# A change to a kernel

A Trainium2 kernel in raw Bass. Each change is traced through the code before it is run; then its result is given, and at the end why.

## The inputs

From the reference program:

~~~python
kernel_name = 'mk_adaln_ffn_d1_seqx_r8_3888e0'
~~~

The reference program's inputs, by name, type and shape:

~~~text
x: float32 [8, 128, 256]
cond_2048: float32 [8, 256]
L0_cond_Wq: float32 [128, 128]
L0_cond_Wk: float32 [128, 128]
L0_cond_Wv: float32 [128, 128]
L0_cond_b: float32 [1]
L0_ffn_w_gate: float32 [1024, 256]
L0_ffn_w_up: float32 [1024, 256]
L0_ffn_w_down: float32 [256, 1024]
L0_ffn_ln_weight: float32 [1024]
~~~

## The kernel

This version passes the check below. Parts that the changes do not touch are left out, as marked.

~~~python
import concourse.bass as bass
from concourse import mybir
from contextlib import ExitStack
B, C, T = 8, 128, 256
NH, DH = 16, 8
I = 1024
P = 128
NHP = NH // 2
QT = T // P
SLOTS = 7
SCALE = 1.0 / DH ** 0.5
NEG = 1.0e30
EPS = 1e-5
RMS_EPS = 1e-6
QMAX = 127.0
MAGIC = 12582912.0
NP_RING = 6
def adaln_ffn_kernel(nc, x, cond, wqT, wkT, wvT, att_b, wgT, wuT, wdT, ln_w, out):
    f32 = mybir.dt.float32
    bf16 = mybir.dt.bfloat16
    ALU = mybir.AluOpType
    ACT = mybir.ActivationFunctionType
    AX = mybir.AxisListType
    k_scr = nc.dram_tensor("k_scr", (B, SLOTS, 2, DH, NHP * T), bf16).ap()
    q_scr = nc.dram_tensor("q_scr", (B, SLOTS, 2, DH, NHP * T), bf16).ap()
    ctx = ExitStack()
    with ctx:
        def sb(name, shape, dt):
            return ctx.enter_context(nc.sbuf_tensor(name, shape, dt))
        def pb(name, shape, dt):
            return ctx.enter_context(nc.psum_tensor(name, shape, dt))
        def sem(name):
            return ctx.enter_context(nc.semaphore(name))
        x_sb = sb("x_sb", [P, B, T], f32)
        mask_bc = sb("mask_bc", [P, B, T], f32)
        mask8 = sb("mask8", [B, T], f32)
        b8 = sb("b8", [B, 1], f32)
        bias_t = sb("bias_t", [B, 4, T], f32)
        bias_parts = sb("bias_parts", [B, 3, T], bf16)
        ones8 = sb("ones8", [B, 1, T], bf16)
        zeros8 = sb("zeros8", [B, 1, T], bf16)
        wqk_sb = sb("wqk_sb", [P, 2, C], f32)
        wv_sb = sb("wv_sb", [P, C], f32)
        ident_f = sb("ident_f", [P, P], f32)
        ident_b = sb("ident_b", [P, P], bf16)
        ones_f = sb("ones_f", [P, P], f32)
        qk_f = sb("qk_f", [P, 2, T], f32)
        qk_r = sb("qk_r", [P, 2, T], f32)
        parts = sb("parts", [P, 2, 2, 3, T], bf16)
        k_st = [sb(f"k_st{r}", [P, NHP, T], bf16) for r in range(3)]
        q_bd = [sb(f"q_bd{r}", [P, 2, NHP, T], bf16) for r in range(3)]
        v_pad = [sb(f"v_pad{r}", [P, QT, NH, 32], f32) for r in range(3)]
# ... lines 53 to 66 left out
        w_f = sb("w_f", [P, 3, 2048], f32)
        w_q = sb("w_q", [P, 3, 2048], bf16)
        w_junk = sb("w_junk", [P, 2048], f32)
        w_abs = sb("w_abs", [P, 3], f32)
# ... lines 71 to 73 left out
        ln_bc = sb("ln_bc", [P, I], f32)
# ... lines 75 to 84 left out
        half_neg = sb("half_neg", [P, 1], f32)
# ... lines 86 to 101 left out
        y_ps = bank[2]
        misc = bank[3]
        misc_b = misc[:, :].bitcast(bf16)
        consts_in = sem("consts_in")
        x_in = [sem(f"x_in{r}") for r in range(2)]
        w_in = sem("w_in")
        mask_in = sem("mask_in")
        const_rows = sem("const_rows")
        scr_in = [sem(f"scr_in{r}") for r in range(2)]
        stack_in = [sem(f"stack_in{r}") for r in range(3)]
        nm_in = [sem(f"nm_in{r}") for r in range(2)]
        out_done = [sem(f"out_done{r}") for r in range(2)]
        zeroed = sem("zeroed")
        v_zeroed = sem("v_zeroed")
        ident_ready = sem("ident_ready")
        bias_step = sem("bias_step")
        small_const = sem("small_const")
        abs_done = sem("abs_done")
# ... lines 120 to 123 left out
        qk_copied = sem("qk_copied")
        k_masked = sem("k_masked")
        hi_ready = sem("hi_ready")
        parts_step = sem("parts_step")
# ... lines 128 to 164 left out
        LAG = 3
        FIRST, LAST = -4, B + 1
        def has(b):
            return 0 <= b < B
        block = ctx.enter_context(nc.Block())
        @block.sync
        def _(sp):
            sp.dma_start(x_sb[:, 0, :], x[0]).then_inc(x_in[0], 16)
            sp.dma_start(wqk_sb[:, 0, :], wqT).then_inc(consts_in, 16)
            sp.dma_start(wqk_sb[:, 1, :], wkT).then_inc(consts_in, 16)
            sp.dma_start(mask8[:, :], cond).then_inc(mask_in, 16)
            sp.dma_start(b8[:, :], att_b.partition_broadcast(B)).then_inc(mask_in, 16)
            sp.dma_start(x_sb[:, 1:B, :], x[1:B].rearrange("b c t -> c b t")).then_inc(x_in[1], 16)
            sp.dma_start(mask_bc[:, :, :].rearrange("p b t -> p (b t)"),
                         cond.rearrange("b t -> (b t)").partition_broadcast(P)).then_inc(consts_in, 16)
            sp.dma_start(wv_sb[:, :], wvT).then_inc(consts_in, 16)
            sp.wait_ge(small_const, 2)
            sp.wait_ge(bias_step, 8)
            for i in range(2):
                for part in range(3):
                    sp.dma_start(k_scr[:, SLOTS - 1, i, part].rearrange("b (h t) -> b h t", t=T),
                                 bias_parts[:, part:part + 1, :].to_broadcast([B, NHP, T])).then_inc(const_rows, 16)
                for scr, r0, r1, src in ((k_scr, 3, 6, ones8), (k_scr, 6, 8, zeros8),
                                         (q_scr, 0, 3, ones8), (q_scr, 3, 8, zeros8)):
                    sp.dma_start(scr[:, SLOTS - 1, i, r0:r1].rearrange("b r (h t) -> b (r h) t", t=T),
                                 src[:, :, :].to_broadcast([B, (r1 - r0) * NHP, T])).then_inc(const_rows, 16)
            def load_stacks(b):
                sp.wait_ge(scr_in[b % 2], 96 * (b // 2 + 1))
                if b == 0:
                    sp.wait_ge(const_rows, 14 * 16)
                    sp.wait_ge(zeroed, 6)
                if b >= 3:
                    sp.wait_ge(t_ready, 16 * (b - 2))
                for i in range(2):
                    sp.dma_start(q_bd[b % 3][64 * i:64 * i + 8 * SLOTS, i].rearrange("p h t -> p (h t)"),
                                 q_scr[b, :, i]).then_inc(stack_in[b % 3], 16)
                    sp.dma_start(k_st[b % 3][64 * i:64 * i + 8 * SLOTS].rearrange("p h t -> p (h t)"),
                                 k_scr[b, :, i]).then_inc(stack_in[b % 3], 16)
            def load_max_rows(b, tau):
                g = 2 * b + tau
                sp.wait_ge(nm_rows_ready, g + 1)
                for i in range(2):
                    sp.dma_start(q_bd[b % 3][64 * i + 51:64 * i + 54, i, 4 * tau:4 * tau + 4, :],
                                 nm_rows[12 * i:12 * i + 12, g % 2, :]).then_inc(nm_in[g % 2], 16)
            def store_parts(b):
                sp.wait_ge(parts_step, 3 * (b + 1))
                for scr, side in ((q_scr, 0), (k_scr, 1)):
                    src = parts[:, b % 2, side]
                    if side == 0:
                        lots = ((0, 3, src[:, 0:1, :].to_broadcast([P, 3, T])),
                                (3, 5, src[:, 1:2, :].to_broadcast([P, 2, T])), (5, 6, src[:, 2:3, :]))
                    else:
                        lots = ((0, 3, src[:, 0:3, :]), (3, 5, src[:, 0:2, :]), (5, 6, src[:, 0:1, :]))
                    for s0, s1, rows in lots:
                        sp.dma_start(scr[b, s0:s1].rearrange("s i d (h t) -> (i d h) s t", t=T), rows)\
                          .then_inc(scr_in[b % 2], 16)
            for n in range(FIRST, LAST + 1):
                if has(n):
                    load_max_rows(n, 1)
                if has(n + 2):
                    load_stacks(n + 2)
                if has(n + 3):
                    store_parts(n + 3)
                if has(n + 1):
                    load_max_rows(n + 1, 0)
            for b in range(B):
                sp.wait_ge(o_ready, b + 1)
                sp.dma_start(out[b], o_sb[:, b % 2, :]).then_inc(out_done[b % 2], 16)
            for r in range(2):
                sp.wait_ge(out_done[r], 16 * (B // 2))
        @block.gpsimd
        def _(pool):
            pool.memset(ones8[:, :, :], 1.0).then_inc(small_const, 1)
            pool.memset(zeros8[:, :, :], 0.0).then_inc(small_const, 1)
            for r in range(3):
                pool.memset(k_st[r][:, :, :].bitcast(f32), 0.0).then_inc(zeroed, 1)
            pool.memset(ones_f[:, :], 1.0).then_inc(small_const, 1)
            pool.memset(half_neg[:, :], -0.5).then_inc(small_const, 1)
            pool.memset(ident_f[:, :], 0.0).then_inc(ident_ready, 1)
            pool.memset(ident_b[:, :], 0.0).then_inc(ident_ready, 1)
            pool.wait_ge(ident_ready, 2)
            for m in (ident_f, ident_b):
                pool.affine_select(out=m[:, :], in_=m[:, :], compare_op=ALU.not_equal, fill=1.0,
                                   base=0, pattern=[[-1, P]], channel_multiplier=1).then_inc(ident_ready, 1)
            pool.dma_start(w_f[:, 0, :].rearrange("p (a n) -> p a n", a=2),
                           wgT.rearrange("(a p) n -> p a n", p=P)).then_inc(w_in, 16)
            pool.dma_start(w_f[:, 1, :].rearrange("p (a n) -> p a n", a=2),
                           wuT.rearrange("(a p) n -> p a n", p=P)).then_inc(w_in, 16)
            pool.dma_start(w_f[:, 2, :].rearrange("p (a n) -> p a n", a=8),
                           wdT.rearrange("(a p) n -> p a n", p=P)).then_inc(w_in, 16)
            pool.dma_start(ln_bc[:, :], ln_w.partition_broadcast(P)).then_inc(w_in, 16)
            for r in range(3):
                pool.memset(v_pad[r][:, :, :, :], 0.0).then_inc(v_zeroed, 1)
            def negate_maxes(b, tau):
                g = 2 * b + tau
                m = maxes[:, b % 2, tau, :].rearrange("p (a h) -> p a h", h=4)
                part = [nm_parts[:, :, :, k, :].rearrange("p q i h -> p (q i) h") for k in range(3)]
                r = [nm_t[:, k, :].rearrange("p (a h) -> p a h", h=4) for k in range(2)]
                pool.wait_ge(s_maxed, 8 * b + 4 * tau + 4)
                if g:
                    pool.wait_ge(nmT_ready, g)
                pool.tensor_scalar(part[0], m, -1.0, 1.0, ALU.mult, ALU.mult).then_inc(nm_step, 1)
                pool.wait_ge(nm_step, 5 * g + 1)
                pool.tensor_tensor(r[0], m, part[0], ALU.add).then_inc(nm_step, 1)
                pool.wait_ge(nm_step, 5 * g + 2)
                pool.tensor_scalar(part[1], r[0], -1.0, 1.0, ALU.mult, ALU.mult).then_inc(nm_step, 1)
                pool.wait_ge(nm_step, 5 * g + 3)
                pool.tensor_tensor(r[1], r[0], part[1], ALU.add).then_inc(nm_step, 1)
                pool.wait_ge(nm_step, 5 * g + 4)
                pool.tensor_scalar(part[2], r[1], -1.0, 1.0, ALU.mult, ALU.mult).then_inc(nm_step, 1)
            def round_y(b):
                pool.wait_ge(ym_ready, b + 1)
                if b:
                    pool.wait_ge(yqT_ready, b)
                pool.tensor_scalar(y_q[:, :], y_m[:, :], 1.0, -MAGIC, ALU.mult, ALU.add).then_inc(yq_ready, 1)
            def split_parts(b):
                lot = parts[:, b % 2]
                pool.wait_ge(hi_ready, b + 1)
                if b:
                    pool.wait_ge(parts_step, 3 * b)
                pool.tensor_tensor(qk_r[:, :, :], qk_f[:, :, :], lot[:, :, 0, :], ALU.subtract).then_inc(parts_step, 1)
                pool.wait_ge(parts_step, 3 * b + 1)
                pool.tensor_scalar(lot[:, :, 1, :], qk_r[:, :, :], 1.0, 1.0, ALU.mult, ALU.mult).then_inc(parts_step, 1)
                pool.wait_ge(parts_step, 3 * b + 2)
                pool.tensor_tensor(lot[:, :, 2, :], qk_r[:, :, :], lot[:, :, 1, :], ALU.subtract)\
                    .then_inc(parts_step, 1)
            def quantize_weights(step):
                m, k = divmod(step, 3)
                if k == 0:
                    pool.wait_ge(wscale_step, 3)
                    pool.wait_ge(abs_done, 3)
                    pool.tensor_scalar(w_f[:, m, :], w_f[:, m, :], w_mean[:, m:m + 1], w_neg[:, m:m + 1], ALU.min, ALU.max)\
                        .then_inc(wq_step, 1)
                elif k == 1:
                    pool.wait_ge(wq_step, step)
                    pool.tensor_scalar(w_f[:, m, :], w_f[:, m, :], w_inv[:, m:m + 1], MAGIC, ALU.mult, ALU.add).then_inc(wq_step, 1)
                else:
                    pool.wait_ge(wq_step, step)
                    pool.tensor_scalar(w_q[:, m, :], w_f[:, m, :], 1.0, -MAGIC, ALU.mult, ALU.add).then_inc(wq_step, 1)
            weight_steps = {1: (0,), 2: (1,), 3: (2,), 4: (3,), 5: (4, 5), 6: (6, 7), 7: (8,)}
            for n in range(FIRST, LAST + 1):
                if has(n):
                    negate_maxes(n, 1)
                if has(n - 2):
                    round_y(n - 2)
                if has(n + 3):
                    split_parts(n + 3)
                if has(n + 1):
                    negate_maxes(n + 1, 0)
                for step in weight_steps.get(n, ()):
                    quantize_weights(step)
                if has(n + 4):
                    b = n + 4
                    pool.wait_ge(qk_copied, b + 1)
                    if b == 0:
                        pool.wait_ge(consts_in, 64)
                    pool.tensor_tensor(qk_f[:, 1, :], qk_f[:, 1, :], mask_bc[:, b, :], ALU.mult).then_inc(k_masked, 1)
            pool.wait_ge(w_in, 64)
            def weight_hidden(u):
                b, f = divmod(u, 2)
                pool.wait_ge(hid_done, u + 1)
                if b >= 2:
                    pool.wait_ge(hm_done, b - 1)
                pool.tensor_tensor(hw[:, b % 2, 512 * f:512 * f + 512], hid[:, b % 2, f, :],
                                   ln_bc[:, 512 * f:512 * f + 512], ALU.mult).then_inc(hw_done, 1)
            def hidden_rms(b):
                c = slice(b, b + 1)
                pool.wait_ge(sq_done, b + 1)
                pool.tensor_scalar(h_ms[:, c], h_ssq[:, c], u_sq[:, c], RMS_EPS, ALU.mult, ALU.add).then_inc(hs_pool, 1)
                pool.wait_ge(hs_pool, 4 * b + 1)
                pool.tensor_tensor(h_rs[:, c], h_ms[:, c], half_neg[:, :], ALU.pow).then_inc(hs_pool, 1)
                pool.wait_ge(hs_pool, 4 * b + 2)
                pool.tensor_scalar(h_lim[:, c], h_ms[:, c], h_rs[:, c], u_eps[:, c], ALU.mult, ALU.mult)\
                    .then_inc(hs_pool, 1)
                pool.tensor_tensor(h_kr[:, c], h_rs[:, c], u_down[:, c], ALU.mult).then_inc(hs_pool, 1)
            pool.wait_ge(scales_ready, 5)
            for b in range(B + 1):
# ... lines 342 to 348 left out
        def _(act):
            def exponentials(t):
                act.wait_ge(t_ready, t + 1)
                if t >= NP_RING:
                    act.wait_ge(pv_done, (t - NP_RING) // 2 + 1)
                act.activation(probs[:, t % NP_RING].rearrange("p i t -> p (i t)"), t_ps[t % 2][:, :],
                               ACT.Exp, scale=SCALE).then_inc(exp_done, 1)
# ... lines 356 to 363 left out
            def place_values(b):
# ... lines 365 to 371 left out
                for s in range(2):
                    act.activation(dst[:, :, s, 9 * s:9 * s + DH], vv[:, :, s, :], ACT.Copy).then_inc(v_padded, 1)
                act.wait_ge(v_padded, 2 * b + 2)
                act.sem_inc(misc_free, 1)
            def copy_max_rows(b, tau):
                g = 2 * b + tau
                act.wait_ge(nmT_ready, g + 1)
                if g >= 2:
                    act.wait_ge(nm_in[g % 2], 32 * (g // 2))
                act.activation(nm_rows[:, g % 2, :], misc_b[0:24, 0:QT * P], ACT.Copy).then_inc(nm_rows_ready, 1)
                act.wait_ge(nm_rows_ready, g + 1)
                act.sem_inc(misc_free, 1)
            def copy_y_ints(b):
                act.wait_ge(yqT_ready, b + 1)
                act.activation(ffn_x[:, :, b, :], misc_b[:, 0:T].rearrange("p (a c) -> p a c", a=QT), ACT.Copy)\
                    .then_inc(ffn_x_ready, 1)
                act.wait_ge(ffn_x_ready, b + 1)
                act.sem_inc(misc_free, 1)
            def copy_qk(b):
                act.wait_ge(qk_ready, b + 1)
                if b:
                    act.wait_ge(parts_step, 3 * b - 2)
                act.activation(qk_f[:, :, :].rearrange("p a t -> p (a t)"), misc[:, :], ACT.Copy)\
                    .then_inc(qk_copied, 1)
                act.wait_ge(qk_copied, b + 1)
                act.sem_inc(misc_free, 1)
            def high_parts(b):
                act.wait_ge(k_masked, b + 1)
                if b >= 2:
                    act.wait_ge(scr_in[b % 2], 96 * (b // 2))
                act.activation(parts[:, b % 2, :, 0, :], qk_f[:, :, :], ACT.Copy).then_inc(hi_ready, 1)
            def sum_weights():
                act.wait_ge(w_in, 64)
                for m in range(3):
                    if m:
                        act.wait_ge(abs_done, m)
                    act.activation(w_junk[:, :], w_f[:, m, :], ACT.Abs, accum_out=w_abs[:, m:m + 1])\
                        .then_inc(abs_done, 1)
            for n in range(FIRST, LAST + 1):
                if n == 0:
                    sum_weights()
                for k in range(8):
                    pair = 8 * n + k - LAG
                    ongoing = 0 <= pair < 8 * B
# ... lines 416 to 434 left out
                        copy_max_rows(n + 1, 0)
                    if ongoing:
                        exponentials(2 * pair + 1)
                    if k == 1 and has(n + 3):
                        high_parts(n + 3)
            def silu_unit(u):
                b, f = divmod(u, 2)
                act.wait_ge(gu_ready, u + 1)
                if u >= 2:
                    act.wait_ge(hid_done, u - 1)
                act.activation(silu_g[:, f, :], s_ps[:, f, 0].rearrange("p a t -> p (a t)"), ACT.Silu,
                               scale=g_scale[:, b:b + 1]).then_inc(silu_done, 1)
            def square_hidden(b):
                act.wait_ge(hid_done, 2 * b + 2)
                if b:
                    act.wait_ge(sq_done, b)
                act.activation(hid_sq[:, :], hid[:, b % 2].rearrange("p f n -> p (f n)"), ACT.Square,
                               accum_out=h_ssq[:, b:b + 1]).then_inc(sq_done, 1)
            def round_hidden(b):
                act.wait_ge(hm_done, b + 1)
                if b >= 2:
                    act.wait_ge(hT_ready, b - 1)
                act.activation(h_q[:, b % 2, :], h_m[:, b % 2, :], ACT.Copy, bias=-MAGIC).then_inc(hq_done, 1)
            def copy_hidden_t(b):
                act.wait_ge(hT_ready, b + 1)
                if b >= 2:
                    act.wait_ge(down_ready, b - 1)
                act.activation(h_T[:, b % 2].rearrange("p a t -> p (a t)"), t_ps[b % 2][:, :].bitcast(bf16), ACT.Copy)\
                    .then_inc(hT_copied, 1)
# ... lines 464 to 474 left out
                    copy_hidden_t(b - 3)
        @block.vector
        def _(dve):
            for r in range(3):
                dve.memset(q_bd[r][:, :, :, :].rearrange("p i h t -> p (i h t)").bitcast(f32), 0.0)\
                   .then_inc(zeroed, 1)
            dve.wait_ge(mask_in, 32)
            dve.tensor_scalar(bias_t[:, 0, :], mask8[:, :], 1.0, NEG, ALU.subtract, ALU.mult).then_inc(bias_step, 1)
            dve.wait_ge(bias_step, 1)
            dve.scalar_tensor_tensor(out=bias_t[:, 1, :], in0=mask8[:, :], scalar=b8[:, 0:1], in1=bias_t[:, 0, :],
                                     op0=ALU.mult, op1=ALU.add).then_inc(bias_step, 1)
            dve.wait_ge(bias_step, 2)
            dve.tensor_scalar(bias_t[:, 0, :], bias_t[:, 1, :], 1.0 / SCALE, None, ALU.mult).then_inc(bias_step, 1)
            dve.wait_ge(bias_step, 3)
            dve.tensor_copy(bias_parts[:, 0, :], bias_t[:, 0, :]).then_inc(bias_step, 1)
            dve.wait_ge(bias_step, 4)
            dve.tensor_tensor(bias_t[:, 2, :], bias_t[:, 0, :], bias_parts[:, 0, :], ALU.subtract).then_inc(bias_step, 1)
            dve.wait_ge(bias_step, 5)
            dve.tensor_copy(bias_parts[:, 1, :], bias_t[:, 2, :]).then_inc(bias_step, 1)
            dve.wait_ge(bias_step, 6)
            dve.tensor_tensor(bias_t[:, 3, :], bias_t[:, 2, :], bias_parts[:, 1, :], ALU.subtract).then_inc(bias_step, 1)
            dve.wait_ge(bias_step, 7)
            dve.tensor_copy(bias_parts[:, 2, :], bias_t[:, 3, :]).then_inc(bias_step, 1)
            dve.wait_ge(v_zeroed, 3)
            for r in range(3):
                ones_at = v_pad[r][:, :, :, :].rearrange("p k (a s) n -> p (k a) s n", s=2)
                for s in range(2):
                    dve.memset(ones_at[:, :, s, 9 * s + DH:9 * s + DH + 1], 1.0).then_inc(small_const, 1)
            def mean_weights():
                dve.wait_ge(wsum_ready, 1)
                dve.tensor_scalar(w_mean[:, :], misc[:, 0:3], 1.0 / (I * T), EPS, ALU.mult, ALU.max)\
                   .then_inc(wscale_step, 1)
                dve.wait_ge(wscale_step, 1)
                dve.sem_inc(misc_free, 1)
                dve.reciprocal(w_inv[:, :], w_mean[:, :]).then_inc(wscale_step, 1)
                dve.tensor_scalar(w_neg[:, :], w_mean[:, :], -1.0, None, ALU.mult).then_inc(wscale_step, 1)
            for n in range(FIRST, LAST + 1):
                for k in range(8):
                    if n == 0 and k == 6:
                        mean_weights()
                    if k == 6 and has(n - 1):
                        b = n - 1
# ... lines 517 to 520 left out
                        for s in range(2):
                            dve.reciprocal(y_rec[:, :, :, s], y4[:, :, :, 9 * s + DH]).then_inc(yn_step, 1)
                        dve.wait_ge(yn_step, 4 * b + 2)
                        yo = y_n[:, :, :].rearrange("p q (t j s d) -> p (q t) j s d", j=4, s=2, d=DH)
                        for s in range(2):
                            dve.tensor_tensor(yo[:, :, :, s, :], y4[:, :, :, 9 * s:9 * s + DH],
                                              y_rec[:, :, :, s:s + 1].to_broadcast([P, 4, 4, DH]),
                                              ALU.mult).then_inc(yn_step, 1)
                        dve.wait_ge(yn_step, 4 * b + 4)
                        dve.sem_inc(misc_free, 1)
                    if k == 0 and has(n - 2):
# ... lines 532 to 536 left out
                        dve.tensor_scalar(y_step[:, b:b + 1], y_amax[:, b:b + 1], EPS, 1.0 / QMAX,
                                          ALU.max, ALU.mult).then_inc(yq_scale, 1)
                        dve.wait_ge(yq_scale, 3 * b + 2)
                        dve.reciprocal(y_qs[:, b:b + 1], y_step[:, b:b + 1]).then_inc(yq_scale, 1)
# ... lines 541 to 567 left out
            def hidden_maximum(b):
                dve.wait_ge(hw_done, 2 * b + 2)
                dve.tensor_reduce(h_amax[:, b:b + 1], hw[:, b % 2, :], AX.X, ALU.max, apply_absolute_value=True)\
                   .then_inc(amax_done, 1)
# ... lines 572 to 590 left out
            def add_residual(b):
# ... lines 592 to 595 left out
                dve.scalar_tensor_tensor(out=o_sb[:, b % 2, :], in0=bank[2 + b % 2][:, 0:T], scalar=h_os[:, b:b + 1],
                                         in1=x_sb[:, b, :], op0=ALU.mult, op1=ALU.add).then_inc(o_ready, 1)
            for b in range(B + 4):
                if b < B:
# ... lines 600 to 613 left out
        def _(pe):
            held = [0]
            def take_misc():
                if held[0]:
                    pe.wait_ge(misc_free, held[0])
                held[0] += 1
            def add_weight_sums():
                take_misc()
                pe.wait_ge(small_const, 4)
                pe.wait_ge(abs_done, 3)
                pe.matmul(misc[:, 0:3], ones_f[:, :], w_abs[:, :], start=True, stop=True).then_inc(wsum_ready, 1)
            def project_qk(b):
                take_misc()
                pe.wait_ge(x_in[min(b, 1)], 16)
                if b == 0:
                    pe.wait_ge(consts_in, 64)
                for side in range(2):
                    last = pe.matmul(misc[:, side * T:side * T + T], wqk_sb[:, side, :], x_sb[:, b, :],
                                     start=True, stop=True)
                last.then_inc(qk_ready, 1)
            def project_v(b):
                take_misc()
                for kt in range(QT):
                    last = pe.matmul(misc[:, kt * C:kt * C + C], x_sb[:, b, kt * P:kt * P + P], wv_sb[:, :],
                                     start=True, stop=True)
                last.then_inc(v_ready, 1)
# ... lines 640 to 654 left out
            def scores_t(pair, e):
# ... lines 656 to 664 left out
                pe.matmul(t_ps[t % 2][:, :].rearrange("p (i t) -> p i t", i=2), k_st[b % 3][:, hp, kt * P:kt * P + P],
                          q_bd[b % 3][:, :, hp, :], start=True, stop=True).then_inc(t_ready, 1)
            def values(pair):
                b, w = divmod(pair, 8)
                v, kt = divmod(w, 2)
                tau, s = divmod(v, 2)
                pe.wait_ge(exp_done, 2 * pair + 2)
                if w == 0:
                    pe.wait_ge(v_padded, 2 * b + 2)
                    pe.wait_ge(small_const, 10)
                    if b:
                        pe.wait_ge(y_raw_ready, b)
                for e in range(2):
# ... lines 678 to 684 left out
            def transpose_maxes(b, tau):
                g = 2 * b + tau
                take_misc()
                pe.wait_ge(ident_ready, 4)
                pe.wait_ge(nm_step, 5 * g + 5)
                for qt in range(QT):
                    last = pe.transpose(misc_b[0:24, qt * P:qt * P + P],
                                        nm_parts[:, qt].rearrange("p i k h -> p (i k h)"), ident_b[:, :])
                last.then_inc(nmT_ready, 1)
            def y_to_positions(b):
                take_misc()
                pe.wait_ge(y_raw_ready, b + 1)
                for qt in range(QT):
                    for tau in range(2):
                        a = 2 * qt + tau
                        last = pe.transpose(misc[:, a * P:a * P + P], y_raw[:, tau, qt * P:qt * P + P], ident_f[:, :])
                last.then_inc(yT_ready, 1)
            def y_to_channels(b):
                take_misc()
                pe.wait_ge(yn_step, 4 * b + 4)
                for qt in range(QT):
                    last = pe.transpose(misc[:, qt * P:qt * P + P], y_n[:, qt, :], ident_f[:, :])
                last.then_inc(ync_ready, 1)
            def y_ints_to_positions(b):
                take_misc()
                pe.wait_ge(yq_ready, b + 1)
                for tt in range(QT):
                    last = pe.transpose(misc_b[:, tt * P:tt * P + P], y_q[:, tt * P:tt * P + P], ident_b[:, :])
                last.then_inc(yqT_ready, 1)
            for n in range(FIRST, LAST + 1):
                for k in range(8):
# ... lines 716 to 730 left out
                        project_v(n + 1)
                    if k == 6 and has(n - 1):
                        y_to_positions(n - 1)
                    if k == 6 and n == 0:
                        add_weight_sums()
                    if k == 7 and has(n + 1):
                        transpose_maxes(n + 1, 0)
# ... lines 738 to 743 left out
            def gate_and_up(u):
                b, f = divmod(u, 2)
                if u == 0:
                    pe.wait_ge(wq_step, 9)
                    pe.wait_ge(ffn_x_ready, B)
                    pe.wait_ge(s_maxed, 8 * B)
                if u >= 2:
                    pe.wait_ge(hid_done, u - 1)
                for m in range(2):
                    for a in range(QT):
                        last = pe.matmul(s_ps[:, f, m].rearrange("p a t -> p (a t)"), ffn_x[:, a, b, :],
                                         w_q[:, m, a * I + 512 * f:a * I + 512 * f + 512],
                                         start=(a == 0), stop=(a == QT - 1))
                last.then_inc(gu_ready, 1)
            def transpose_hidden(b):
                pe.wait_ge(hq_done, b + 1)
                if b >= 2:
                    pe.wait_ge(hT_copied, b - 1)
                dst = t_ps[b % 2][:, :].bitcast(bf16)
                for c in range(8):
                    last = pe.transpose(dst[:, c * P:c * P + P], h_q[:, b % 2, c * P:c * P + P], ident_b[:, :])
                last.then_inc(hT_ready, 1)
# ... lines 766 to 779 left out
                    gate_and_up(2 * b + 1)
                if has(b - 2):
                    transpose_hidden(b - 2)
_INS = ["x", "cond", "wqT", "wkT", "wvT", "att_b", "wgT", "wuT", "wdT", "ln_w"]
def kernel(x, cond_2048, L0_cond_Wq, L0_cond_Wk, L0_cond_Wv, L0_cond_b, L0_ffn_w_gate, L0_ffn_w_up,
           L0_ffn_w_down, L0_ffn_ln_weight):
    import numpy as np
    import concourse.bacc as bacc
    from concourse.bass_utils import run_bass_kernel_spmd as run
    def by_row_order(w):
        w = np.asarray(w).reshape(2, 2, 2, 2, DH, C)
        return np.ascontiguousarray(w.transpose(5, 1, 4, 0, 3, 2).reshape(C, C))
    def t(w):
        return np.ascontiguousarray(np.asarray(w).T)
    given = [np.ascontiguousarray(x), np.ascontiguousarray(cond_2048), by_row_order(L0_cond_Wq),
             by_row_order(L0_cond_Wk), t(L0_cond_Wv), np.ascontiguousarray(L0_cond_b), t(L0_ffn_w_gate),
             t(L0_ffn_w_up), t(L0_ffn_w_down), np.ascontiguousarray(L0_ffn_ln_weight)]
    nc = bacc.Bacc("TRN2", target_bir_lowering=False, num_devices=1)
    arrays, args = {}, []
    for name, a in zip(_INS, given):
        arrays["in_" + name] = a
        args.append(nc.dram_tensor("in_" + name, a.shape, mybir.dt.from_np(a.dtype), kind="ExternalInput").ap())
    out = nc.dram_tensor("out_0", (B, C, T), mybir.dt.float32, kind="ExternalOutput").ap()
    adaln_ffn_kernel(nc, *args, out)
    return run(nc, [arrays], core_ids=[0]).results[0]["out_0"]
~~~

## The check

Each version is built for the chip and then run in the instruction-level simulator with its race detector on. The run must end, and the outputs must be finite and agree with the reference within bounds. A version can fail by a data race, a semaphore race, a deadlock, NaN or inf, wrong values, a read of memory that it has not written, or a refusal by the build. The simulator fills memory that was never written with NaN and refuses most reads of bytes that still belong to an earlier tile.

## Change 1, to the kernel above

~~~diff
--- before.py
+++ after.py
@@ -15,7 +15,7 @@
 QMAX = 127.0
 MAGIC = 12582912.0
 NP_RING = 6
-def adaln_ffn_kernel(nc, x, cond, wqT, wkT, wvT, att_b, wgT, wuT, wdT, ln_w, out):
+def adaln_ffn_kernel(nc, x, cond, wqkT, wvT, att_b, wgT, wuT, wdT, ln_w, out):
     f32 = mybir.dt.float32
     bf16 = mybir.dt.bfloat16
     ALU = mybir.AluOpType
@@ -102,16 +102,23 @@
         y_ps = bank[2]
         misc = bank[3]
         misc_b = misc[:, :].bitcast(bf16)
-        consts_in = sem("consts_in")
-        x_in = [sem(f"x_in{r}") for r in range(2)]
-        w_in = sem("w_in")
+        wqk_in = sem("wqk_in")
+        wv_in = sem("wv_in")
+        x_in = [sem(f"x_in{r}") for r in range(3)]
+        mask_bc_in = [sem(f"mask_bc_in{r}") for r in range(3)]
+        w_in = [sem(f"w_in{m}") for m in range(3)]
+        ln_in = sem("ln_in")
         mask_in = sem("mask_in")
+        rows_cleared = sem("rows_cleared")
         const_rows = sem("const_rows")
+        bias_rows_done = sem("bias_rows_done")
         scr_in = [sem(f"scr_in{r}") for r in range(2)]
         stack_in = [sem(f"stack_in{r}") for r in range(3)]
         nm_in = [sem(f"nm_in{r}") for r in range(2)]
         out_done = [sem(f"out_done{r}") for r in range(2)]
-        zeroed = sem("zeroed")
+        q_zeroed = sem("q_zeroed")
+        k_zeroed = sem("k_zeroed")
+        ones_at_side = sem("ones_at_side")
         v_zeroed = sem("v_zeroed")
         ident_ready = sem("ident_ready")
         bias_step = sem("bias_step")
@@ -166,33 +173,35 @@
         FIRST, LAST = -4, B + 1
         def has(b):
             return 0 <= b < B
+        def store_bias(queue, i, done):
+            queue.wait_ge(bias_step, 9)
+            for part in range(3):
+                queue.dma_start(k_scr[:, SLOTS - 1, i, part].rearrange("b (h t) -> b h t", t=T),
+                                bias_parts[:, part:part + 1, :].to_broadcast([B, NHP, T])).then_inc(done, 16)
         block = ctx.enter_context(nc.Block())
         @block.sync
         def _(sp):
-            sp.dma_start(x_sb[:, 0, :], x[0]).then_inc(x_in[0], 16)
-            sp.dma_start(wqk_sb[:, 0, :], wqT).then_inc(consts_in, 16)
-            sp.dma_start(wqk_sb[:, 1, :], wkT).then_inc(consts_in, 16)
+            def load_inputs(r, b0, b1):
+                sp.dma_start(x_sb[:, b0:b1, :], x[b0:b1].rearrange("b c t -> c b t")).then_inc(x_in[r], 16)
+                sp.dma_start(mask_bc[:, b0:b1, :].rearrange("p b t -> p (b t)"),
+                             cond[b0:b1].rearrange("b t -> (b t)").partition_broadcast(P)).then_inc(mask_bc_in[r], 16)
             sp.dma_start(mask8[:, :], cond).then_inc(mask_in, 16)
             sp.dma_start(b8[:, :], att_b.partition_broadcast(B)).then_inc(mask_in, 16)
-            sp.dma_start(x_sb[:, 1:B, :], x[1:B].rearrange("b c t -> c b t")).then_inc(x_in[1], 16)
-            sp.dma_start(mask_bc[:, :, :].rearrange("p b t -> p (b t)"),
-                         cond.rearrange("b t -> (b t)").partition_broadcast(P)).then_inc(consts_in, 16)
-            sp.dma_start(wv_sb[:, :], wvT).then_inc(consts_in, 16)
-            sp.wait_ge(small_const, 2)
-            sp.wait_ge(bias_step, 8)
+            sp.dma_start(x_sb[:, 0, :], x[0]).then_inc(x_in[0], 16)
+            sp.dma_start(wqk_sb[:, :, :].rearrange("p a c -> p (a c)"), wqkT).then_inc(wqk_in, 16)
+            sp.dma_start(mask_bc[:, 0, :], cond[0].partition_broadcast(P)).then_inc(mask_bc_in[0], 16)
+            sp.wait_ge(rows_cleared, 32)
             for i in range(2):
-                for part in range(3):
-                    sp.dma_start(k_scr[:, SLOTS - 1, i, part].rearrange("b (h t) -> b h t", t=T),
-                                 bias_parts[:, part:part + 1, :].to_broadcast([B, NHP, T])).then_inc(const_rows, 16)
-                for scr, r0, r1, src in ((k_scr, 3, 6, ones8), (k_scr, 6, 8, zeros8),
-                                         (q_scr, 0, 3, ones8), (q_scr, 3, 8, zeros8)):
-                    sp.dma_start(scr[:, SLOTS - 1, i, r0:r1].rearrange("b r (h t) -> b (r h) t", t=T),
-                                 src[:, :, :].to_broadcast([B, (r1 - r0) * NHP, T])).then_inc(const_rows, 16)
+                sp.dma_start(q_scr[:, SLOTS - 1, i, 0:3].rearrange("b r (h t) -> b (r h) t", t=T),
+                             ones8[:, :, :].to_broadcast([B, 3 * NHP, T])).then_inc(const_rows, 16)
             def load_stacks(b):
                 sp.wait_ge(scr_in[b % 2], 96 * (b // 2 + 1))
                 if b == 0:
-                    sp.wait_ge(const_rows, 14 * 16)
-                    sp.wait_ge(zeroed, 6)
+                    sp.wait_ge(const_rows, 5 * 16)
+                    sp.wait_ge(bias_rows_done, 3 * 16)
+                if b < 3:
+                    sp.wait_ge(q_zeroed, b + 1)
+                    sp.wait_ge(k_zeroed, b + 1)
                 if b >= 3:
                     sp.wait_ge(t_ready, 16 * (b - 2))
                 for i in range(2):
@@ -207,24 +216,37 @@
                     sp.dma_start(q_bd[b % 3][64 * i + 51:64 * i + 54, i, 4 * tau:4 * tau + 4, :],
                                  nm_rows[12 * i:12 * i + 12, g % 2, :]).then_inc(nm_in[g % 2], 16)
             def store_parts(b):
-                sp.wait_ge(parts_step, 3 * (b + 1))
-                for scr, side in ((q_scr, 0), (k_scr, 1)):
-                    src = parts[:, b % 2, side]
-                    if side == 0:
-                        lots = ((0, 3, src[:, 0:1, :].to_broadcast([P, 3, T])),
-                                (3, 5, src[:, 1:2, :].to_broadcast([P, 2, T])), (5, 6, src[:, 2:3, :]))
+                q, k = parts[:, b % 2, 0], parts[:, b % 2, 1]
+                for ready, stage in ((hi_ready, b + 1), (parts_step, 3 * b + 2), (parts_step, 3 * b + 3)):
+                    if b == 0 and stage == 2:
+                        store_bias(sp, 0, const_rows)
+                    sp.wait_ge(ready, stage)
+                    if ready is hi_ready:
+                        lots = ((q_scr, 0, 3, q[:, 0:1, :].to_broadcast([P, 3, T])), (k_scr, 5, 6, k[:, 0:1, :]))
+                    elif stage == 3 * b + 2:
+                        lots = ((q_scr, 3, 5, q[:, 1:2, :].to_broadcast([P, 2, T])), (k_scr, 3, 5, k[:, 0:2, :]))
                     else:
-                        lots = ((0, 3, src[:, 0:3, :]), (3, 5, src[:, 0:2, :]), (5, 6, src[:, 0:1, :]))
-                    for s0, s1, rows in lots:
+                        lots = ((q_scr, 5, 6, q[:, 2:3, :]), (k_scr, 0, 3, k[:, 0:3, :]))
+                    for scr, s0, s1, rows in lots:
                         sp.dma_start(scr[b, s0:s1].rearrange("s i d (h t) -> (i d h) s t", t=T), rows)\
                           .then_inc(scr_in[b % 2], 16)
             for n in range(FIRST, LAST + 1):
                 if has(n):
                     load_max_rows(n, 1)
+                if 0 <= n < 3:
+                    sp.dma_start(w_f[:, n, :].rearrange("p (a n) -> p a n", a=(2, 2, 8)[n]),
+                                 (wgT, wuT, wdT)[n].rearrange("(a p) n -> p a n", p=P)).then_inc(w_in[n], 16)
+                if n == 3:
+                    sp.dma_start(ln_bc[:, :], ln_w.partition_broadcast(P)).then_inc(ln_in, 16)
                 if has(n + 2):
                     load_stacks(n + 2)
+                if n == -2:
+                    load_inputs(2, 3, B)
+                    sp.dma_start(wv_sb[:, :], wvT).then_inc(wv_in, 16)
                 if has(n + 3):
                     store_parts(n + 3)
+                if n == -3:
+                    load_inputs(1, 1, 3)
                 if has(n + 1):
                     load_max_rows(n + 1, 0)
             for b in range(B):
@@ -236,25 +258,42 @@
         def _(pool):
             pool.memset(ones8[:, :, :], 1.0).then_inc(small_const, 1)
             pool.memset(zeros8[:, :, :], 0.0).then_inc(small_const, 1)
-            for r in range(3):
-                pool.memset(k_st[r][:, :, :].bitcast(f32), 0.0).then_inc(zeroed, 1)
-            pool.memset(ones_f[:, :], 1.0).then_inc(small_const, 1)
-            pool.memset(half_neg[:, :], -0.5).then_inc(small_const, 1)
+            pool.wait_ge(small_const, 2)
+            for scr, src in ((q_scr, zeros8), (k_scr, ones8)):
+                pool.dma_start(scr[:, SLOTS - 1].rearrange("b i r (h t) -> b (i r h) t", t=T),
+                               src[:, :, :].to_broadcast([B, 2 * DH * NHP, T])).then_inc(rows_cleared, 16)
+            pool.memset(k_st[0][:, :, :].bitcast(f32), 0.0).then_inc(k_zeroed, 1)
+            pool.wait_ge(mask_in, 32)
+            pool.tensor_scalar(bias_t[:, 0, :], mask8[:, :], -1.0, NEG, ALU.add, ALU.mult).then_inc(bias_step, 1)
+            pool.tensor_scalar(bias_t[:, 1, :], mask8[:, :], b8[:, 0:1], 1.0, ALU.mult, ALU.mult).then_inc(bias_step, 1)
+            pool.wait_ge(bias_step, 2)
+            pool.tensor_tensor(bias_t[:, 2, :], bias_t[:, 0, :], bias_t[:, 1, :], ALU.add).then_inc(bias_step, 1)
+            pool.wait_ge(bias_step, 3)
+            pool.tensor_scalar(bias_t[:, 0, :], bias_t[:, 2, :], 1.0 / SCALE, 1.0, ALU.mult, ALU.mult)                .then_inc(bias_step, 1)
+            pool.wait_ge(bias_step, 4)
+            pool.tensor_scalar(bias_parts[:, 0, :], bias_t[:, 0, :], 1.0, 1.0, ALU.mult, ALU.mult)                .then_inc(bias_step, 1)
+            pool.wait_ge(bias_step, 5)
+            pool.tensor_tensor(bias_t[:, 1, :], bias_t[:, 0, :], bias_parts[:, 0, :], ALU.subtract)                .then_inc(bias_step, 1)
+            pool.wait_ge(bias_step, 6)
+            pool.tensor_scalar(bias_parts[:, 1, :], bias_t[:, 1, :], 1.0, 1.0, ALU.mult, ALU.mult)                .then_inc(bias_step, 1)
+            pool.wait_ge(bias_step, 7)
+            pool.tensor_tensor(bias_t[:, 3, :], bias_t[:, 1, :], bias_parts[:, 1, :], ALU.subtract)                .then_inc(bias_step, 1)
+            pool.wait_ge(bias_step, 8)
+            pool.tensor_scalar(bias_parts[:, 2, :], bias_t[:, 3, :], 1.0, 1.0, ALU.mult, ALU.mult)                .then_inc(bias_step, 1)
+            store_bias(pool, 1, bias_rows_done)
+            pool.memset(ident_b[:, :], 0.0).then_inc(ident_ready, 1)
             pool.memset(ident_f[:, :], 0.0).then_inc(ident_ready, 1)
-            pool.memset(ident_b[:, :], 0.0).then_inc(ident_ready, 1)
             pool.wait_ge(ident_ready, 2)
-            for m in (ident_f, ident_b):
+            for m in (ident_b, ident_f):
                 pool.affine_select(out=m[:, :], in_=m[:, :], compare_op=ALU.not_equal, fill=1.0,
                                    base=0, pattern=[[-1, P]], channel_multiplier=1).then_inc(ident_ready, 1)
-            pool.dma_start(w_f[:, 0, :].rearrange("p (a n) -> p a n", a=2),
-                           wgT.rearrange("(a p) n -> p a n", p=P)).then_inc(w_in, 16)
-            pool.dma_start(w_f[:, 1, :].rearrange("p (a n) -> p a n", a=2),
-                           wuT.rearrange("(a p) n -> p a n", p=P)).then_inc(w_in, 16)
-            pool.dma_start(w_f[:, 2, :].rearrange("p (a n) -> p a n", a=8),
-                           wdT.rearrange("(a p) n -> p a n", p=P)).then_inc(w_in, 16)
-            pool.dma_start(ln_bc[:, :], ln_w.partition_broadcast(P)).then_inc(w_in, 16)
-            for r in range(3):
+            pool.memset(v_pad[0][:, :, :, :], 0.0).then_inc(v_zeroed, 1)
+            def prepare_rings(r):
+                pool.memset(k_st[r][:, :, :].bitcast(f32), 0.0).then_inc(k_zeroed, 1)
                 pool.memset(v_pad[r][:, :, :, :], 0.0).then_inc(v_zeroed, 1)
+                if r == 2:
+                    pool.memset(ones_f[:, :], 1.0).then_inc(small_const, 1)
+                    pool.memset(half_neg[:, :], -0.5).then_inc(small_const, 1)
             def negate_maxes(b, tau):
                 g = 2 * b + tau
                 m = maxes[:, b % 2, tau, :].rearrange("p (a h) -> p a h", h=4)
@@ -301,25 +340,27 @@
                 else:
                     pool.wait_ge(wq_step, step)
                     pool.tensor_scalar(w_q[:, m, :], w_f[:, m, :], 1.0, -MAGIC, ALU.mult, ALU.add).then_inc(wq_step, 1)
-            weight_steps = {1: (0,), 2: (1,), 3: (2,), 4: (3,), 5: (4, 5), 6: (6, 7), 7: (8,)}
+            weight_steps = {4: (0, 1), 5: (2, 3), 6: (4, 5), 7: (6, 7), 8: (8,)}
             for n in range(FIRST, LAST + 1):
                 if has(n):
                     negate_maxes(n, 1)
                 if has(n - 2):
                     round_y(n - 2)
-                if has(n + 3):
+                if has(n + 3) and n + 3:
                     split_parts(n + 3)
+                    if n + 3 < 3:
+                        prepare_rings(n + 3)
                 if has(n + 1):
                     negate_maxes(n + 1, 0)
                 for step in weight_steps.get(n, ()):
                     quantize_weights(step)
-                if has(n + 4):
+                if has(n + 4) and n + 4:
                     b = n + 4
                     pool.wait_ge(qk_copied, b + 1)
-                    if b == 0:
-                        pool.wait_ge(consts_in, 64)
+                    if b in (1, 3):
+                        pool.wait_ge(mask_bc_in[(b + 1) // 2], 16)
                     pool.tensor_tensor(qk_f[:, 1, :], qk_f[:, 1, :], mask_bc[:, b, :], ALU.mult).then_inc(k_masked, 1)
-            pool.wait_ge(w_in, 64)
+            pool.wait_ge(ln_in, 16)
             def weight_hidden(u):
                 b, f = divmod(u, 2)
                 pool.wait_ge(hid_done, u + 1)
@@ -400,16 +441,12 @@
                 if b >= 2:
                     act.wait_ge(scr_in[b % 2], 96 * (b // 2))
                 act.activation(parts[:, b % 2, :, 0, :], qk_f[:, :, :], ACT.Copy).then_inc(hi_ready, 1)
-            def sum_weights():
-                act.wait_ge(w_in, 64)
-                for m in range(3):
-                    if m:
-                        act.wait_ge(abs_done, m)
-                    act.activation(w_junk[:, :], w_f[:, m, :], ACT.Abs, accum_out=w_abs[:, m:m + 1])\
-                        .then_inc(abs_done, 1)
+            def sum_weights(m):
+                act.wait_ge(w_in[m], 16)
+                if m:
+                    act.wait_ge(abs_done, m)
+                act.activation(w_junk[:, :], w_f[:, m, :], ACT.Abs, accum_out=w_abs[:, m:m + 1]).then_inc(abs_done, 1)
             for n in range(FIRST, LAST + 1):
-                if n == 0:
-                    sum_weights()
                 for k in range(8):
                     pair = 8 * n + k - LAG
                     ongoing = 0 <= pair < 8 * B
@@ -435,8 +472,10 @@
                         copy_max_rows(n + 1, 0)
                     if ongoing:
                         exponentials(2 * pair + 1)
-                    if k == 1 and has(n + 3):
+                    if k == 1 and has(n + 3) and n + 3:
                         high_parts(n + 3)
+                    if k == 3 and 0 <= n - 1 < 3:
+                        sum_weights(n - 1)
             def silu_unit(u):
                 b, f = divmod(u, 2)
                 act.wait_ge(gu_ready, u + 1)
@@ -475,31 +514,28 @@
                     copy_hidden_t(b - 3)
         @block.vector
         def _(dve):
-            for r in range(3):
+            dve.memset(q_bd[0][:, :, :, :].rearrange("p i h t -> p (i h t)").bitcast(f32), 0.0).then_inc(q_zeroed, 1)
+            lot = parts[:, 0]
+            dve.wait_ge(qk_copied, 1)
+            dve.wait_ge(mask_bc_in[0], 16)
+            dve.tensor_tensor(qk_f[:, 1, :], qk_f[:, 1, :], mask_bc[:, 0, :], ALU.mult).then_inc(k_masked, 1)
+            dve.wait_ge(k_masked, 1)
+            dve.tensor_copy(lot[:, :, 0, :], qk_f[:, :, :]).then_inc(hi_ready, 1)
+            dve.wait_ge(hi_ready, 1)
+            dve.tensor_tensor(qk_r[:, :, :], qk_f[:, :, :], lot[:, :, 0, :], ALU.subtract).then_inc(parts_step, 1)
+            dve.wait_ge(parts_step, 1)
+            dve.tensor_copy(lot[:, :, 1, :], qk_r[:, :, :]).then_inc(parts_step, 1)
+            dve.wait_ge(parts_step, 2)
+            dve.tensor_tensor(lot[:, :, 2, :], qk_r[:, :, :], lot[:, :, 1, :], ALU.subtract).then_inc(parts_step, 1)
+            for r in range(1, 3):
                 dve.memset(q_bd[r][:, :, :, :].rearrange("p i h t -> p (i h t)").bitcast(f32), 0.0)\
-                   .then_inc(zeroed, 1)
-            dve.wait_ge(mask_in, 32)
-            dve.tensor_scalar(bias_t[:, 0, :], mask8[:, :], 1.0, NEG, ALU.subtract, ALU.mult).then_inc(bias_step, 1)
-            dve.wait_ge(bias_step, 1)
-            dve.scalar_tensor_tensor(out=bias_t[:, 1, :], in0=mask8[:, :], scalar=b8[:, 0:1], in1=bias_t[:, 0, :],
-                                     op0=ALU.mult, op1=ALU.add).then_inc(bias_step, 1)
-            dve.wait_ge(bias_step, 2)
-            dve.tensor_scalar(bias_t[:, 0, :], bias_t[:, 1, :], 1.0 / SCALE, None, ALU.mult).then_inc(bias_step, 1)
-            dve.wait_ge(bias_step, 3)
-            dve.tensor_copy(bias_parts[:, 0, :], bias_t[:, 0, :]).then_inc(bias_step, 1)
-            dve.wait_ge(bias_step, 4)
-            dve.tensor_tensor(bias_t[:, 2, :], bias_t[:, 0, :], bias_parts[:, 0, :], ALU.subtract).then_inc(bias_step, 1)
-            dve.wait_ge(bias_step, 5)
-            dve.tensor_copy(bias_parts[:, 1, :], bias_t[:, 2, :]).then_inc(bias_step, 1)
-            dve.wait_ge(bias_step, 6)
-            dve.tensor_tensor(bias_t[:, 3, :], bias_t[:, 2, :], bias_parts[:, 1, :], ALU.subtract).then_inc(bias_step, 1)
-            dve.wait_ge(bias_step, 7)
-            dve.tensor_copy(bias_parts[:, 2, :], bias_t[:, 3, :]).then_inc(bias_step, 1)
-            dve.wait_ge(v_zeroed, 3)
-            for r in range(3):
-                ones_at = v_pad[r][:, :, :, :].rearrange("p k (a s) n -> p (k a) s n", s=2)
-                for s in range(2):
-                    dve.memset(ones_at[:, :, s, 9 * s + DH:9 * s + DH + 1], 1.0).then_inc(small_const, 1)
+                   .then_inc(q_zeroed, 1)
+            def ones_beside_values():
+                dve.wait_ge(v_zeroed, 3)
+                for r in range(3):
+                    ones_at = v_pad[r][:, :, :, :].rearrange("p k (a s) n -> p (k a) s n", s=2)
+                    for s in range(2):
+                        dve.memset(ones_at[:, :, s, 9 * s + DH:9 * s + DH + 1], 1.0).then_inc(ones_at_side, 1)
             def mean_weights():
                 dve.wait_ge(wsum_ready, 1)
                 dve.tensor_scalar(w_mean[:, :], misc[:, 0:3], 1.0 / (I * T), EPS, ALU.mult, ALU.max)\
@@ -510,7 +546,9 @@
                 dve.tensor_scalar(w_neg[:, :], w_mean[:, :], -1.0, None, ALU.mult).then_inc(wscale_step, 1)
             for n in range(FIRST, LAST + 1):
                 for k in range(8):
-                    if n == 0 and k == 6:
+                    if n == 0 and k == 1:
+                        ones_beside_values()
+                    if n == 4 and k == 3:
                         mean_weights()
                     if k == 6 and has(n - 1):
                         b = n - 1
@@ -624,15 +662,17 @@
                 pe.matmul(misc[:, 0:3], ones_f[:, :], w_abs[:, :], start=True, stop=True).then_inc(wsum_ready, 1)
             def project_qk(b):
                 take_misc()
-                pe.wait_ge(x_in[min(b, 1)], 16)
+                pe.wait_ge(x_in[(b + 1) // 2 if b < 3 else 2], 16)
                 if b == 0:
-                    pe.wait_ge(consts_in, 64)
+                    pe.wait_ge(wqk_in, 16)
                 for side in range(2):
                     last = pe.matmul(misc[:, side * T:side * T + T], wqk_sb[:, side, :], x_sb[:, b, :],
                                      start=True, stop=True)
                 last.then_inc(qk_ready, 1)
             def project_v(b):
                 take_misc()
+                if b == 0:
+                    pe.wait_ge(wv_in, 16)
                 for kt in range(QT):
                     last = pe.matmul(misc[:, kt * C:kt * C + C], x_sb[:, b, kt * P:kt * P + P], wv_sb[:, :],
                                      start=True, stop=True)
@@ -671,7 +711,8 @@
                 pe.wait_ge(exp_done, 2 * pair + 2)
                 if w == 0:
                     pe.wait_ge(v_padded, 2 * b + 2)
-                    pe.wait_ge(small_const, 10)
+                    if b < 3:
+                        pe.wait_ge(ones_at_side, 6)
                     if b:
                         pe.wait_ge(y_raw_ready, b)
                 for e in range(2):
@@ -731,7 +772,7 @@
                         project_v(n + 1)
                     if k == 6 and has(n - 1):
                         y_to_positions(n - 1)
-                    if k == 6 and n == 0:
+                    if k == 3 and n == 4:
                         add_weight_sums()
                     if k == 7 and has(n + 1):
                         transpose_maxes(n + 1, 0)
@@ -780,7 +821,7 @@
                     gate_and_up(2 * b + 1)
                 if has(b - 2):
                     transpose_hidden(b - 2)
-_INS = ["x", "cond", "wqT", "wkT", "wvT", "att_b", "wgT", "wuT", "wdT", "ln_w"]
+_INS = ["x", "cond", "wqkT", "wvT", "att_b", "wgT", "wuT", "wdT", "ln_w"]
 def kernel(x, cond_2048, L0_cond_Wq, L0_cond_Wk, L0_cond_Wv, L0_cond_b, L0_ffn_w_gate, L0_ffn_w_up,
            L0_ffn_w_down, L0_ffn_ln_weight):
     import numpy as np
@@ -791,8 +832,8 @@
         return np.ascontiguousarray(w.transpose(5, 1, 4, 0, 3, 2).reshape(C, C))
     def t(w):
         return np.ascontiguousarray(np.asarray(w).T)
-    given = [np.ascontiguousarray(x), np.ascontiguousarray(cond_2048), by_row_order(L0_cond_Wq),
-             by_row_order(L0_cond_Wk), t(L0_cond_Wv), np.ascontiguousarray(L0_cond_b), t(L0_ffn_w_gate),
+    wqkT = np.concatenate([by_row_order(L0_cond_Wq), by_row_order(L0_cond_Wk)], axis=1)
+    given = [np.ascontiguousarray(x), np.ascontiguousarray(cond_2048), wqkT, t(L0_cond_Wv), np.ascontiguousarray(L0_cond_b), t(L0_ffn_w_gate),
              t(L0_ffn_w_up), t(L0_ffn_w_down), np.ascontiguousarray(L0_ffn_ln_weight)]
     nc = bacc.Bacc("TRN2", target_bir_lowering=False, num_devices=1)
     arrays, args = {}, []
~~~

### Trace

1. Hunks in order.
 - Signature: `wqT`, `wkT` become `wqkT`.
 - Semaphores: `consts_in`, `w_in`, `zeroed` are split; `rows_cleared`, `bias_rows_done` and `ones_at_side` are new.
 - `store_bias`: three k_scr row DMAs for one `i`, on a given queue.
 - sync: input loads regrouped; constant rows of scratch slot 6 now two q rows DMAs plus bias; `store_parts` in three stages; weight loads moved to n = 0..3.
 - gpsimd: two clearing DMAs, the bias chain, `store_bias(pool, 1, ...)`, identity order, `prepare_rings`, later weight steps, batch 0 skipped.
 - ScalarE: `sum_weights(m)` one by one; `high_parts(0)` removed.
 - VectorE: batch 0 mask and split; ones beside values at n = 0; `mean_weights` at n = 4, k = 3.
 - TensorE: new waits for x, wqk, wv and ones; `add_weight_sums` at n = 4, k = 3.
 - Host: q and k weights concatenated.

2. Inputs. `x_in[(b + 1) // 2 if b < 3 else 2]` gives 0, 1, 1, 2 for b = 0, 1, 2, 3. The loads are x[0], x[1:3], x[3:8], so each batch waits on its own load. mask_bc: VectorE waits `mask_bc_in[0]` for batch 0, and gpsimd waits index 1 at b = 1 and index 2 at b = 3. Those cover columns 1:3 and 3:8. `wqk_in` and `wv_in` reach 16 before first use. The concatenation along axis 1 gives [128, 256], which matches `wqk_sb` flattened. All covered.

3. Values of the constant rows. Previously k rows 3:6 were one and 6:8 zero. Now k_scr rows 0:8 are filled with ones, rows 0:3 then take the bias. q_scr is filled with zeros and rows 0:3 take ones. Do k rows 6 and 7 equal to one change the scores? The matching q rows 6 and 7 are zero, so their product is zero. Rows 3:6 of q are replaced by the negated maxima through `q_bd[...51...54]`, against ones in k. The intended values are right if the writes land in the intended order.

4. Order of those writes on sync. `sp.wait_ge(rows_cleared, 32)` needs both clearing DMAs, each worth 16. After it sp writes q rows 0:3 for both `i`, and later `store_bias(sp, 0, const_rows)`. These overwrite cleared rows after the clear has landed. `const_rows` reaches 2*16 + 3*16 = 80, which is `5 * 16`. Sync is sound.

5. Order of those writes on gpsimd. The second clearing DMA has destination `k_scr[:, 6]` with both `i` and rows 0..7, all ones, incrementing `rows_cleared`. Later, `store_bias(pool, 1, bias_rows_done)` writes `k_scr[:, 6, 1, part]`, parts 0..2: the same DRAM bytes as rows 0:3 of i = 1. Does gpsimd wait on `rows_cleared` between them? Its waits are `small_const` 2, `mask_in` 32, `bias_step` 2 through 8, and in `store_bias` `queue.wait_ge(bias_step, 9)`. None is `rows_cleared`.

6. Can an indirect chain order them? `bias_step` is incremented only by gpsimd instructions. `mask_in` is incremented by the two sync loads issued before sync's wait on `rows_cleared`. `small_const` 2 precedes the clear. So no path leads from completion of the clear to the issue of the bias stores. What remains is that both DMAs were issued from the one gpsimd queue. The Trainium skill's DMA page says descriptors on one engine's queue start in order but an earlier write need not have finished when a later one completes, that nothing orders DMAs across the 16 engines, and that the completion semaphore is the ordering an author has. Two unordered writes to one DRAM region therefore exist; if the ones land last, the bias of half the heads is lost. The reads in `load_stacks` wait for both writers and do not repair their mutual order.

7. The gpsimd bias chain itself. Step 1 is (mask - 1) * NEG, step 2 mask * b, step 3 the sum after `bias_step` 2. Each later reader waits for the preceding count, and `bias_t[:, 1]` is overwritten at count 6 after its read at count 3. Nine increments meet the 9 in `store_bias`. All operands are SBUF, on partitions 0..7.

8. Batch 0 split on VectorE. `k_masked` goes to 1, then `hi_ready` 1, `parts_step` 1, 2, 3, each followed by its wait where read. ScalarE `copy_qk(1)` waits `parts_step` 1, so qk_f is free. Could gpsimd meet a count too early? `split_parts(1)` waits `hi_ready` 2 and `parts_step` 3; its mask product for b = 1 needs `qk_copied` 2, which lies after `parts_step` 1 and thus after `k_masked` 1. Counters have one order.

9. `store_parts`. Stages for b = 0 wait on `hi_ready` 1, `parts_step` 2, `parts_step` 3; for b = 7 on `hi_ready` 8, `parts_step` 23, 24. Stage 2 sends q part 1 and k parts 0:2, both ready; stage 3 the rest. Six DMAs give 96, the constant `load_stacks` expects. `store_bias` sits before the stage 2 wait of b = 0 and waits on `bias_step`, which needs only `mask_in`, so it cannot stall for ever.

10. Rings. `load_stacks(b)` for b < 3 waits `q_zeroed` and `k_zeroed` at b + 1. gpsimd clears ring 1 at n = -2 and ring 2 at n = -1, after `split_parts(1)` and `split_parts(2)`; sync reaches `load_stacks(1)` at n = -1 and `load_stacks(2)` at n = 0. No circular need appears. VectorE's ones wait `v_zeroed` 3, and `values` waits `ones_at_side` 6 = 3 rings * 2. The columns 8 and 17 miss the value columns 0:8 and 9:17. The start of `place_values` is left out.

11. Weights. Sync loads w_f[n] at n = 0, 1, 2; ScalarE sums m at n = m + 1, k = 3, the last at n = 3. TensorE at n = 4 waits `abs_done` 3 and `small_const` 4, the latter reached in `prepare_rings(2)`. VectorE's `mean_weights` at the same point supplies `wscale_step` 3, and gpsimd step 0 follows at n = 4. Steps 0..8 end at n = 8, inside LAST = 9, giving `wq_step` 9. The surrounding TensorE misc order at k = 3 is partly left out; nothing printed makes a cycle.

12. Weighing. The single open place is step 5: the ones-fill of k_scr slot 6 and the i = 1 bias stores write the same DRAM bytes without a semaphore between them. A race detector that follows completion semaphores should report it before any value is compared. The doubt is whether it treats DMAs of one gpsimd queue as ordered; in that case the remaining printed lines hold. The forecast is a data race.

Verdict before the run: it fails with a data race (chance of passing: 35 in 100).

### Result

The version failed with a data race.

~~~text
RaceCondition: Single-core race (core 0)
WRITE(k_scr) without proper synchronization with prior op WRITE(k_scr) that updates rows_cleared to 32, but this WRITE only waited on rows_cleared >= 0. Both are SDMA packets (numbered per (queue, engine) ring, over the whole run, in the order their producers registered them): prior is packets on SWDGE queue 0 (qPoolDynamic) engines 8,9,10,11,12,13,14,15 (#1 on engine 0); current is packets on SWDGE queue 0 (qPoolDynamic) engines 0,1,2,3,4,5,6,7 (#2 on engine 0): the two DMAs spray these bytes over their engines differently (or the simulator does not know which engine moves which byte of one o [cut]
Prior Instruction I-270 :  PL DMACopy out=[dt.bfloat16@k_scr_set+196608:[[229376, 8], [256, 128], [1, 256]]] in=[dt.bfloat16@ones8_set:[[256, 8], [0, 128], [1, 256]]] queue=qPoolDynamic mode=Copy oob_is_err=True cce_op=AluOpType.bypass single_packet=False ant_dge_precooked=False  update:S[rows_cleared]+=16
Current Instruction I-290 :  PL DMACopy wait:S[bias_step]>=9 out=[dt.bfloat16@k_scr_set+212992:[[229376, 8], [256, 8], [1, 256]]] in=[dt.bfloat16@bias_parts_set:[[768, 8], [0, 8], [1, 256]]] queue=qPoolDynamic mode=Copy oob_is_err=True cce_op=AluOpType.bypass single_packet=False ant_dge_precooked=False  update:S[bias_rows_done]+=16
~~~

## Trying a fix

Step 5 found this. I-270 is the ones fill of `k_scr` slot 6 (offset 196608, `rows_cleared` to 32); I-290 is the first `i = 1` bias store (offset 212992, 16384 elements further), waiting only on `bias_step` 9. gpsimd must see both clears land before its three bias stores.

~~~diff
--- before.py
+++ after.py
@@ -281,4 +281,5 @@
             pool.wait_ge(bias_step, 8)
             pool.tensor_scalar(bias_parts[:, 2, :], bias_t[:, 3, :], 1.0, 1.0, ALU.mult, ALU.mult)                .then_inc(bias_step, 1)
+            pool.wait_ge(rows_cleared, 32)
             store_bias(pool, 1, bias_rows_done)
             pool.memset(ident_b[:, :], 0.0).then_inc(ident_ready, 1)
~~~

The wait puts all three gpsimd bias stores after both clearing DMAs, worth 16 each, so 32 is reachable. Those DMAs need only `small_const` 2, already met, so no cycle forms. No count changes, and sync already waits for 32 before its own row stores. The remaining risk is a second fault hidden behind this one, perhaps where the moved weight sums meet left-out users of `misc`; the printed waits elsewhere look complete. Chance of passing: 85 in 100.

The patched version passed the check.

The run confirms that the added wait removes the reported race and that no other fault shows in the check; the patched version was not run on a chip. The patch cures the fault. It gives up the overlap of gpsimd's bias stores, and of the identity memsets queued behind them, with the two clears. The count is shared, so the `q_scr` clear is awaited too. The forecast's risk at `misc` was a guess at left-out lines.

## Why change 1 failed

The deciding rule comes from the Trainium skill's DMA page: where two DMAs write the same bytes, the full completion count of the first orders the second after it; a shared queue does not. The sync side kept to it with `sp.wait_ge(rows_cleared, 32)`. Before change 1, each constant row was written once, with no prior fill. By that page the result on a chip could be wrong: ones landing late would replace bias rows of half the heads (not run).

The trace in hindsight. The forecast was right. Step 5 decided it, by listing every gpsimd wait before the bias stores and finding no `rows_cleared`; step 6 closed the indirect routes. Step 12's doubt, whether the checker "treats DMAs of one gpsimd queue as ordered", is settled for this pair: the message puts them on the same queue but on different engines and still reports a race. Step 10 rested partly on the left-out start of `place_values`, and step 11 on TensorE lines left out; the patched version, with one wait added, passed the check.

To carry over. When a change fills a region by DMA and later DMAs overwrite part of it, check that every queue that overwrites, the filling queue included, is ordered after the fill's completion, for example by a wait for its full completion count, directly or through a chain of waits that starts from it.
